# A change to a kernel

A Trainium2 kernel in Tile. Each change is traced through the code before it is run; then its result is given, and at the end why.

## The inputs

From the reference program:

~~~python
kernel_name = 'mk_adaln_d2_jaxref_r8_933be4'
~~~

The reference program's inputs, by name, type and shape:

~~~text
L0_attn_x: float32 [4, 1024, 128]
L0_attn_Wq: float32 [128, 128]
L0_attn_bq: float32 [128]
L0_attn_Wk: float32 [128, 128]
L0_attn_bk: float32 [128]
L0_attn_Wv: float32 [128, 128]
L0_attn_bv: float32 [128]
L0_attn_Wo: float32 [128, 128]
L0_attn_bo: float32 [128]
L0_ffn_gate_w: float32 [16, 128]
L0_ffn_gate_bias: float32 [16]
L0_ffn_w1: float32 [16, 64, 128]
L0_ffn_w2: float32 [16, 128, 64]
L0_ffn_w3: float32 [16, 64, 128]
L0_ffn_ws1: float32 [64, 128]
L0_ffn_ws2: float32 [128, 64]
L0_ffn_ws3: float32 [64, 128]
L0_c: float32 [4, 128]
L0_wmod: float32 [128, 768]
L1_attn_w_qkv: float32 [384, 128]
L1_attn_w_out: float32 [128, 128]
L1_ffn_wqkv: float32 [2, 128, 1536]
L1_ffn_q_scale: float32 [2, 64]
L1_ffn_k_scale: float32 [2, 64]
L1_ffn_wo: float32 [2, 512, 128]
L1_ffn_ln_g: float32 [2, 128]
L1_ffn_ln_b: float32 [2, 128]
L1_ffn_w1: float32 [2, 128, 682]
L1_ffn_b1: float32 [2, 682]
L1_ffn_w2: float32 [2, 341, 128]
L1_ffn_b2: float32 [2, 128]
L1_c: float32 [4, 128]
L1_wmod: float32 [128, 768]
~~~

## The kernel

This version passes the check below. Parts that the changes do not touch are left out, as marked.

~~~python
from contextlib import ExitStack
import numpy as np
import concourse.bass as bass
import concourse.tile as tile
from concourse import mybir
from concourse._compat import with_exitstack
from concourse.masks import make_identity
F32 = mybir.dt.float32
BF16 = mybir.dt.bfloat16
AF = mybir.ActivationFunctionType
ALU = mybir.AluOpType
AX = mybir.AxisListType
PSUM = bass.MemoryType.PSUM
P = 128
B, N, D = 4, 1024, 128
NT = N // P
BLK = 512
NB = N // BLK
NEG = -1.0e30
H0 = 16
E, INTER, TOPK, NG, TOPG = 16, 64, 4, 4, 2
PREFIX = 16
HEADS, DH, DEPTH = 8, 64, 2
HID = 341
CH = (128, 128, 85)
V_BO, V_LG, V_LB, V_B1, V_B2, V_END = 0, 1, 3, 5, 17, 19
C1_END = 1360
R_BQ, R_BV, R_GB, R_QK, R_END = 0, 128, 256, 272, 272 + 2 * 2 * DH
@with_exitstack
def adaln_blocks(ctx: ExitStack, tc: tile.TileContext, a: dict, out: bass.AP):
    nc = tc.nc
    pe, act, dve, pool = nc.tensor, nc.scalar, nc.vector, nc.gpsimd
    cp = ctx.enter_context(tc.tile_pool(name="const", bufs=1))
    res = ctx.enter_context(tc.tile_pool(name="res", bufs=1))
    def const(name, shape, dtype=F32):
        return cp.tile(shape, dtype, tag=name, name=name)
    def const0(name, shape):
        return c0.tile(shape, F32, tag=name, name=name)
    def bc(ap, shape):
        return ap.unsqueeze(len(ap.shape)).to_broadcast(shape)
    hp = ctx.enter_context(tc.tile_pool(name="hT", bufs=1))
    both = ctx.enter_context(ExitStack())
    pre = both.enter_context(tc.tile_pool(name="pre", bufs=1, side="right"))
    ctx0 = ctx.enter_context(ExitStack())
    c0 = ctx0.enter_context(tc.tile_pool(name="const0", bufs=1))
    xp = ctx0.enter_context(tc.tile_pool(name="xin", bufs=4))
    xin = []
    def load_x(b):
        t = xp.tile([P, NT, D], F32, tag="xin", name=f"xin{b}")
        nc.sync.dma_start(out=t, in_=a["x"][b * N : (b + 1) * N, :].rearrange("(t p) d -> p t d", p=P))
        xin.append(t)
# ... lines 52 to 60 left out
    cols = const("cols", [P, V_END])
# ... lines 62 to 69 left out
    ident = const("ident", [P, P])
# ... lines 71 to 73 left out
    nhalf = const("nhalf", [P, 4])
    pool.memset(nhalf, -0.5)
    xT = [res.tile([P, N], F32, tag=f"xT{b}", name=f"xT{b}") for b in range(B)]
    mods = []
    with tc.tile_pool(name="modps", bufs=2, space=PSUM) as mp:
        sc = const("sc", [P, 2, B])
        act.activation(sc, cT, AF.Silu)
        for blk in range(2):
            ps = mp.tile([P, 6, B], F32, tag="mod", name=f"modps{blk}")
# ... lines 83 to 88 left out
            for j in (2, 5):
                sgn = cp.tile([P, B], F32, tag=f"sgn{blk}{j}", name=f"sgn{blk}{j}")
                dve.tensor_scalar(sgn, m[:, j, :], 0.0, 2.0, ALU.is_ge, ALU.mult)
                mag = cp.tile([P, B], F32, tag=f"mag{blk}{j}", name=f"mag{blk}{j}")
                dve.tensor_scalar(mag, m[:, j, :], -1.0, None, ALU.mult)
                dve.tensor_tensor(mag, mag, m[:, j, :], ALU.max)
                dve.tensor_scalar(mag, mag, 0.25, None, ALU.max)
                dve.scalar_tensor_tensor(m[:, j, :], sgn, -1.0, mag, ALU.add, ALU.mult)
            mods.append(m)
    def ln_in(tp, src, wp, name):
        if src is not None:
            for i in range(4):
                pe.transpose(tp[:, i, :], src[:, i * P : (i + 1) * P], ident)
        st = wp.tile([P, 4, 6], F32, tag="st", name=f"st_{name}")
        mv = wp.tile([P, 4, 2], F32, tag="mv", name=f"mv_{name}")
        for i in range(4):
            dve.bn_stats(st[:, i, :], tp[:, i, :])
        for i in range(4):
            dve.bn_aggr(mv[:, i, :], st[:, i, :])
        xh = wp.tile([P, 4, D], F32, tag="xh", name=f"xh_{name}")
        dve.tensor_tensor(xh, tp, mv[:, :, 0:1].to_broadcast([P, 4, D]), ALU.subtract)
        rv = wp.tile([P, 4, 1], F32, tag="rv", name=f"rv_{name}")
        pool.tensor_scalar(rv, mv[:, :, 1:2], 1e-5, None, ALU.add)
        pool.tensor_tensor(rv, rv, nhalf[:, 0:4].unsqueeze(2), ALU.pow)
        pool.tensor_tensor(xh, xh, rv.to_broadcast([P, 4, D]), ALU.mult)
        return xh
    def ln_out(tq, xh, dst, scale, bias):
        for i in range(4):
            pe.transpose(tq[:, i * P : (i + 1) * P], xh[:, i, :], ident)
        act.activation(dst, tq, AF.Identity, bias=bias, scale=scale)
    m = mods[0]
    hT = [hp.tile([P, N], F32, tag=f"hT{b}", name=f"hT{b}") for b in range(B)]
    wgate = const0("wgate", [P, E])
    nc.sync.dma_start(out=wgate, in_=a["wgate"])
    tri = const0("tri", [P, NG * NG])
    nc.sync.dma_start(out=tri, in_=a["tri"].partition_broadcast(P))
    w1 = const0("w1", [P, E * INTER])
    nc.sync.dma_start(out=w1, in_=a["w1"])
    w3 = const0("w3", [P, E * INTER])
    nc.sync.dma_start(out=w3, in_=a["w3"])
# ... lines 129 to 143 left out
    with tc.tile_pool(name="mkp", bufs=1) as wp:
        mk32 = wp.tile([P, 2 * P + 64], F32, tag="mk32", name="mk32")
        nc.sync.dma_start(out=mk32, in_=a["masks"])
        dve.tensor_copy(mk, mk32)
        c32 = wp.tile([P, C1_END], F32, tag="c32", name="c32")
# ... lines 149 to 157 left out
    KB = 32
    W3 = 3 * KB
    NC = N // KB
    NG8 = B * NT
    hm32, hm64 = hx[:, 0:32], hx[:, 32:96]
    ps = both.enter_context(tc.tile_pool(name="ps", bufs=1, space=PSUM))
    kept1 = {}
    odd = []
    def of(b):
        return odd[0] if b % 2 else pre
    def queries(b, k):
        s = slice(k * BLK, (k + 1) * BLK)
        if k == 0:
            kept1[b, "q"] = of(b).tile([P, N], F32, tag="q", name=f"q1_{b}")
        qp = ps.tile([P, BLK], F32, tag="m", name=f"qp_{b}_{k}")
        pe.matmul(qp, lhsT=wqkv1[:, 0, :], rhs=hT[b][:, s], start=True, stop=True)
        act.activation(kept1[b, "q"][:, s], qp, AF.Copy, scale=scale1)
    def keys(b, k):
        s = slice(k * BLK, (k + 1) * BLK)
        if k == 0:
            kept1[b, "kx"] = of(b).tile([P, NC, 4, KB], F32, tag="kx", name=f"kx_{b}")
            kept1[b, "kg"] = of(b).tile([P, H0, PREFIX], F32, tag="kg", name=f"kg_{b}")
            kept1[b, "nmt"] = of(b).tile([P, N + 2 * KB], BF16, tag="nmt", name=f"nmt_{b}")
            pool.memset(kept1[b, "nmt"][:, N:], 0.0)
        kx, kg = kept1[b, "kx"], kept1[b, "kg"]
        kp = ps.tile([P, BLK], F32, tag="m", name=f"kp_{b}_{k}")
        pe.matmul(kp, lhsT=wqkv1[:, 1, :], rhs=hT[b][:, s], start=True, stop=True)
        kt = pre.tile([P, BLK], F32, tag="k", name=f"k1_{b}_{k}", bufs=2)
# ... lines 186 to 196 left out
    def prefix_values(b):
        hr = pre.tile([P, 8, PREFIX], F32, tag="hrg", name=f"hrg_{b}", bufs=2)
        pool.tensor_copy(hr, hT[b][:, 0:PREFIX].unsqueeze(1).to_broadcast([P, 8, PREFIX]))
        vp = ps.tile([P, D], F32, tag="m", name=f"vgp_{b}")
        pe.matmul(vp, lhsT=hr.rearrange("p h k -> p (h k)"), rhs=wqkv1[:, 2, :], start=True, stop=True)
        vg = pre.tile([P, 2, 64], F32, tag="vg", name=f"vg_{b}", bufs=2)
        dve.tensor_tensor(vg, vp.rearrange("p (g c) -> p g c", g=2), hm64.unsqueeze(1).to_broadcast([P, 2, 64]), ALU.mult)
        kept1[b, "vg"] = vg
    def scores(b, t):
        nt = f"{b}_{t}"
        q1, kx, kg = kept1[b, "q"], kept1[b, "kx"], kept1[b, "kg"]
        S = [ps.tile([P, 512], F32, tag="s", name=f"s_{nt}_{j}", bufs=4) for j in range(4)]
# ... lines 209 to 226 left out
        mx = pre.tile([P, H0], F32, tag="mx", name=f"mx_{nt}", bufs=3)
        for j in range(4):
            dve.tensor_reduce(mx[:, 4 * j : 4 * j + 4], sv[j], AX.X, ALU.max, negate=True)
        nm = pre.tile([P, 4, 2, H0], BF16, tag="nm", name=f"nm_{nt}", bufs=3)
# ... lines 231 to 234 left out
    def maxima(b, t):
        nm, S = kept1[b, t, "nm"]
        tp = S[:, 448:512].bitcast(BF16)
        pe.transpose(tp, nm.rearrange("p r l h -> p (r l h)"), identb)
        act.copy(kept1[b, "nmt"][:, t * P : (t + 1) * P], tp)
# ... lines 240 to 242 left out
    with (
        tc.tile_pool(name="b0d", bufs=2, space=bass.MemoryType.DRAM) as dr,
        tc.tile_pool(name="b0c", bufs=1) as wc,
        tc.tile_pool(name="b0r", bufs=1) as wr,
        tc.tile_pool(name="b0b", bufs=2) as wb,
        tc.tile_pool(name="b0", bufs=3) as wp,
        tc.manual_schedule(engines={mybir.EngineType.PE}),
    ):
        kept = {}
        def mid(name, shape=(P, BLK)):
            return ps.tile(list(shape), F32, tag="t", name=name, bufs=2)
        def blk(k):
            return slice(k * BLK, (k + 1) * BLK)
        def norm0(b, k):
            kept[b, k, "xh"] = ln_in(xin[b][:, 4 * k : 4 * k + 4, :], None, wp, f"h0_{b}_{k}")
        def features(b, k):
            tp = mid(f"xtr_{b}_{k}")
            for i in range(4):
                pe.transpose(tp[:, i * P : (i + 1) * P], xin[b][:, 4 * k + i, :], ident)
            act.copy(xT[b][:, blk(k)], tp)
        def norm_in(b, k, nm):
            kept[b, k, "xh"] = ln_in(mid(f"in_{nm}_{b}_{k}", (P, 4, D)), xT[b][:, blk(k)], wp, f"{nm}_{b}_{k}")
        def norm_out(b, k, nm, mm, jscale, jbias):
            ln_out(mid(f"out_{nm}_{b}_{k}"), kept.pop((b, k, "xh")), hT[b][:, blk(k)], mm[:, jscale, b : b + 1], mm[:, jbias, b : b + 1])
        def qv(b, k, half):
            nm = f"{b}_{k}"
            if half == 0:
                q = kept[b, k, "q"] = wp.tile([P, 4, D], F32, tag="q", name=f"q_{nm}")
                v = kept[b, k, "v"] = wp.tile([P, 4, D + 1], F32, tag="v", name=f"v_{nm}")
# ... lines 272 to 283 left out
            red = wp.tile([P, 4 * H0], F32, tag="red", name=f"red_{nm}")
# ... lines 285 to 287 left out
            sm = wp.tile([P, 4 * H0], F32, tag="sm", name=f"sm_{nm}")
# ... lines 289 to 291 left out
            ek = kept[b, k, "ek"] = wp.tile([P, 4, D], F32, tag="ek", bufs=2, name=f"ek_{nm}")
            act.activation(ek, q, AF.Exp)
        def context(b, k):
            if k == 0:
                kept[b, "qT"] = wb.tile([P, N], F32, tag="qT", name=f"qT0_{b}")
                kept[b, "ctx"] = ps.tile([P, D + 1], F32, tag="m", name=f"ctx_{b}")
# ... lines 298 to 306 left out
            rs = wp.tile([P, 1], F32, tag="rs", name=f"rs_{b}")
            dve.reciprocal(rs, cps[:, D : D + 1])
            cx = kept[b, "cx"] = wp.tile([P, H0, 8], F32, tag="cx", name=f"cx_{b}")
            dve.tensor_scalar(cx, cps[:, 0:D].rearrange("p (h e) -> p h e", e=8), rs, s_attn, ALU.mult, ALU.mult)
            dve.tensor_tensor(cx, cx, bc(hm16, [P, H0, 8]), ALU.mult)
        def turn_context(b):
            tp = mid(f"cxtr_{b}")
            pe.transpose(tp[:, 0:P], kept[b, "cx"].rearrange("p h e -> p (h e)"), ident)
            kept[b, "cxT"] = wp.tile([P, D], F32, tag="cxT", name=f"cxT_{b}")
            act.copy(kept[b, "cxT"], tp[:, 0:P])
        def join_context(b):
            mps = mid(f"mps_{b}")
            pe.matmul(mps[:, 0:D], lhsT=kept[b, "cxT"], rhs=wo0, start=True, stop=True)
            kept[b, "mo"] = wp.tile([P, D], F32, tag="mo", name=f"mo_{b}")
            act.copy(kept[b, "mo"], mps[:, 0:D])
        def attended(b, k):
            ops = mid(f"o0_{b}_{k}")
            pe.matmul(ops, lhsT=kept[b, "mo"], rhs=kept[b, "qT"][:, blk(k)], start=True, stop=True)
            og = wp.tile([P, BLK], F32, tag="og", bufs=2, name=f"og_{b}_{k}")
            act.activation(og, ops, AF.Identity, bias=gabo[:, b : b + 1], scale=m[:, 2, b : b + 1])
            pool.tensor_tensor(xT[b][:, blk(k)], xT[b][:, blk(k)], og, ALU.add)
        def group_rank(gm, nm):
            shape = [P, NT, NG, NG]
            own, other = gm.unsqueeze(3).to_broadcast(shape), gm.unsqueeze(2).to_broadcast(shape)
            eq, gt = wr.tile(shape, F32, tag="geq", name=f"geq_{nm}"), wr.tile(shape, F32, tag="ggt", name=f"ggt_{nm}")
# ... lines 332 to 337 left out
            r = wr.tile([P, NT, NG], F32, tag="rank", name=f"rank_{nm}")
            dve.tensor_reduce(r, gt, AX.X, ALU.add)
            return r
        run_ = [wr.tile([P, NT, 8 + E], F32, tag=f"run{i}", name=f"run{i}") for i in range(3)]
        for x in run_:
            pool.memset(x[:, :, 0:8], 0.0)
        def route(b):
# ... lines 345 to 347 left out
            so = wr.tile([P, NT, E], F32, tag="so", name=f"so_{b}")
            act.activation(so, lg, AF.Sigmoid)
            sb = wr.tile([P, NT, E], F32, tag="sb", name=f"sb_{b}")
            dve.tensor_tensor(sb, so, rows[:, R_GB : R_GB + E].unsqueeze(1).to_broadcast([P, NT, E]), ALU.add)
            gm = wr.tile([P, NT, NG], F32, tag="gm", name=f"gm_{b}")
# ... lines 353 to 355 left out
            pen = wr.tile([P, NT, NG], F32, tag="pen", name=f"pen_{b}")
# ... lines 357 to 361 left out
            top = wr.tile([P, NT, 8], F32, tag="top", name=f"top_{b}")
# ... lines 363 to 368 left out
            n = wr.tile([P, NT, 1], F32, tag="above", name=f"above_{b}")
# ... lines 370 to 375 left out
            cb = kept[b, "comb"] = wr.tile([P, NT, E], F32, tag="comb", name=f"comb{b}", bufs=2)
            dve.tensor_tensor(cb, sb, so, ALU.mult)
        def spread(b, k):
            tp = mid(f"combtr_{b}_{k}")
            for i in range(4):
                pe.transpose(tp[0:E, i * P : (i + 1) * P], kept[b, "comb"][:, 4 * k + i, :], ident)
            ct = wb.tile([E, BLK], F32, tag="ct", name=f"ct_{b}_{k}")
            act.copy(ct, tp[0:E, :])
            cd = dr.tile([E, BLK], F32, tag="cd", name=f"cd_{b}_{k}")
            nc.sync.dma_start(out=cd, in_=ct)
            cw = kept[b, k, "cw"] = wc.tile([P, E // 2, BLK], F32, tag="cw", name=f"cw_{b}_{k}", bufs=2)
            for e in range(E):
                j = e % 2 * INTER
                nc.sync.dma_start(out=cw[j : j + INTER, e // 2, :], in_=cd[e : e + 1, :].partition_broadcast(INTER))
        def shared_hidden(b):
            hh = []
            for i in range(2):
                h = ps.tile([P, BLK], F32, tag="s", name=f"hs{i}_{b}", bufs=4)
                for k in range(NB):
                    pe.matmul(h[k * INTER : (k + 1) * INTER, :], lhsT=ws13[:, i, :], rhs=hT[b][:, blk(k)], start=True, stop=True)
                hh.append(h)
            u = wp.tile([P, BLK], F32, tag="u", name=f"us_{b}")
            act.activation(u, hh[0], AF.Silu)
            g = kept[b, "gs"] = wb.tile([P, BLK], F32, tag="gs", name=f"gs_{b}")
            dve.tensor_tensor(g, u, hh[1], ALU.mult)
        def hidden(b, k, c):
            nm = f"{b}_{k}_{c}"
            hh = []
            for w in (w1, w3):
                h = ps.tile([P, BLK], F32, tag="s", name=f"h_{nm}", bufs=4)
                pe.matmul(h, lhsT=w[:, c * P : (c + 1) * P], rhs=hT[b][:, blk(k)], start=True, stop=True)
                hh.append(h)
            u = wp.tile([P, BLK], F32, tag="u", name=f"u_{nm}")
            act.activation(u, hh[0], AF.Silu)
            pool.tensor_tensor(u, u, kept[b, k, "cw"][:, c, :], ALU.mult)
            g = kept[b, k, c, "g"] = wp.tile([P, BLK], F32, tag="g", name=f"g_{nm}")
            dve.tensor_tensor(g, u, hh[1], ALU.mult)
        def mixed(b, k, c):
            if c == 0:
                kept[b, "y"] = ps.tile([P, BLK], F32, tag="o", name=f"y_{b}_{k}")
                at = slice(k * INTER, (k + 1) * INTER)
                pe.matmul(kept[b, "y"], lhsT=ws2[at, :], rhs=kept[b, "gs"][at, :], start=True, stop=False)
            y = kept[b, "y"]
            pe.matmul(y, lhsT=w2[:, c, :], rhs=kept.pop((b, k, c, "g")), start=False, stop=(c == E // 2 - 1))
            if c == E // 2 - 1:
                dve.scalar_tensor_tensor(xT[b][:, blk(k)], y, m[:, 5, b : b + 1], xT[b][:, blk(k)], ALU.mult, ALU.add)
        rest = (lambda: None,)
        def first(b):
            r = [(norm0, b, 0), (features, b, 0), (norm0, b, 1), (norm_out, b, 0, "h0", m, 1, 0), (features, b, 1)]
            r += [(qv, b, 0, 0), (norm_out, b, 1, "h0", m, 1, 0), (qv, b, 0, 1), (qv, b, 1, 0), (qv, b, 1, 1)]
            return r + [rest, rest, (context, b, 0), rest, (context, b, 1)]
        def second(b):
            r = [(turn_context, b), (join_context, b), (attended, b, 0), (attended, b, 1)]
            r += [rest, (norm_in, b, 0, "h1"), (norm_in, b, 1, "h1"), rest, rest]
            r += [(norm_out, b, 0, "h1", m, 4, 3), (norm_out, b, 1, "h1", m, 4, 3)]
            return r + [(route, b)]
        def third(b):
            mm = mods[1]
            r = [(norm_in, b, k, "h2") for k in range(NB)]
            return r + [(norm_out, b, k, "h2", mm, 1, 0) for k in range(NB)]
        def run(steps):
            for f, *args in steps:
                f(*args)
        def braid(*chains):
            out = []
            for i in range(max(lag + len(c) for lag, c in chains)):
                for lag, c in chains:
                    out += c[max(0, i - lag) : max(0, i - lag + 1)]
            return out
# ... lines 445 to 483 left out
    c1 = ctx.enter_context(tc.tile_pool(name="const1", bufs=1))
    def const1(name, shape):
        return c1.tile(shape, F32, tag=name, name=name)
    wl = []
    for l in range(DEPTH):
# ... lines 489 to 492 left out
        for j, r in enumerate(CH):
            nc.sync.dma_start(out=w[3][:r, j, :], in_=a["mw2"][l][j * P : j * P + r, :])
        wl.append(w)
    abs_ = [const1(f"ab_{l}", [P, 2, NT, 2, DH]) for l in range(DEPTH)]
    hsp = ctx.enter_context(tc.tile_pool(name="hs", bufs=2))
    hs = {}
    def shift(key, b, lo, hi):
        h = hs[key] = hsp.tile([P, hi - lo], F32, tag=f"hs{hi - lo}", name="hs_" + "_".join(map(str, key)))
        nc.sync.dma_start(out=h[0:64, :], in_=hT[b][0:64, lo:hi])
        if lo == 0:
            pool.memset(h[64:128, 0:1], 0.0)
            nc.sync.dma_start(out=h[64:128, 1:], in_=hT[b][64:128, 0 : hi - 1])
        else:
            nc.sync.dma_start(out=h[64:128, :], in_=hT[b][64:128, lo - 1 : hi - 1])
    def rotary(tab, ab, l):
        here = tc.keep_in_program_order
        qk0 = R_QK + l * 2 * DH
        for w in range(2):
            for half in range(2):
                to, of = slice(32 * half, 32 * half + 32), qk0 + w * DH + 32 - 32 * half
                here(pool.tensor_tensor(
                    ab[:, 1, :, w, to], tab[:, 1, :, w, to], rows[:, of : of + 32].unsqueeze(1).to_broadcast([P, NT, 32]), ALU.mult
                ))
            of = qk0 + w * DH
            here(pool.tensor_tensor(
                ab[:, 0, :, w, :], tab[:, 0, :, w, :], rows[:, of : of + DH].unsqueeze(1).to_broadcast([P, NT, DH]), ALU.mult
            ))
        for i in range(2):
            here(pool.tensor_scalar(ab[:, i, :, 0, :], ab[:, i, :, 0, :], 8.0, None, ALU.mult))
    m = mods[1]
    with (
        tc.tile_pool(name="w6o", bufs=1) as wo6,
        tc.tile_pool(name="w6b", bufs=2) as wb,
        tc.tile_pool(name="w6", bufs=3) as wp,
        tc.manual_schedule(engines={mybir.EngineType.PE}),
    ):
        odd.append(wo6)
        tab = wb.tile([P, 2, NT, 2, DH], F32, tag="tab", name="tab", bufs=1)
        nc.sync.dma_start(out=tab, in_=a["tab"])
        def values(b, t):
            hr = wp.tile([P, 4, 4, KB], F32, tag="hr", name=f"hr_{b}_{t}")
            pool.tensor_copy(hr, hT[b][:, t * P : (t + 1) * P].rearrange("p (c k) -> p c k", k=KB).unsqueeze(2).to_broadcast([P, 4, 4, KB]))
            vp = ps.tile([P, 4, D], F32, tag="m", name=f"vp_{b}_{t}")
            for c in range(4):
                pe.matmul(vp[:, c, :], lhsT=hr[:, c].rearrange("p h k -> p (h k)"), rhs=wqkv1[:, 2, :], start=True, stop=True)
            v = wp.tile([P, 16, 32], F32, tag="vb", name=f"vb_{b}_{t}", bufs=4)
            dve.tensor_tensor(v, vp.rearrange("p c (j e) -> p (c j) e", e=32), hm32.unsqueeze(1).to_broadcast([P, 16, 32]), ALU.mult)
            kept1[b, t, "v"] = v
        def weights(b, t, js):
            nt = f"{b}_{t}"
            q1, kx, nmt = kept1[b, "q"], kept1[b, "kx"], kept1[b, "nmt"]
            T = {}
            for j in js:
                rw = slice(32 * j, 32 * j + 32)
                T[j] = ps.tile([P, 4, W3], F32, tag="t", name=f"t_{nt}_{j}", bufs=2)
# ... lines 548 to 560 left out
            for j in js:
                pt = wp.tile([P, 4, W3], F32, tag="pt", name=f"pt_{nt}_{j}", bufs=14)
                act.activation(pt, T[j], AF.Exp)
                kept1[b, t, "p", j] = pt
        def prefix(b, t):
            s = slice(t * P, (t + 1) * P)
            q1, kg, nmt = kept1[b, "q"], kept1[b, "kg"], kept1[b, "nmt"]
            G = kept1.pop("go", None)
            if G is None:
                G = ps.tile([P, 4, P], F32, tag="o", name=f"o_{b}_{t}_x")
            G = G[:, 2:4, :]
# ... lines 572 to 576 left out
            pg = wp.tile([P, 2, P], F32, tag="pg", name=f"pg_{b}_{t}")
            act.activation(pg, G, AF.Exp)
            kept1[b, t, "pg"] = pg
        def outputs(b, t):
            O = ps.tile([P, 4, P], F32, tag="o", name=f"o_{b}_{t}")
# ... lines 582 to 599 left out
            if t % 4 == 0:
                kept1[b, t // 4, "os"] = wb.tile([P, BLK], F32, tag="os", name=f"os_{b}_{t}")
            os = kept1[b, t // 4, "os"]
            rs = wp.tile([P, P], F32, tag="rs", name=f"rs_{b}_{t}")
            dve.reciprocal(rs, O[:, 1, :])
            dve.tensor_tensor(os[:, (t % 4) * P : (t % 4 + 1) * P], O[:, 0, :], rs, ALU.mult)
        def project_out(b, k):
            s = slice(k * BLK, (k + 1) * BLK)
            yp = ps.tile([P, BLK], F32, tag="m", name=f"y1_{b}_{k}")
            pe.matmul(yp, lhsT=wout1, rhs=kept1[b, k, "os"], start=True, stop=True)
            dve.scalar_tensor_tensor(xT[b][:, s], yp, mods[1][:, 2, b : b + 1], xT[b][:, s], ALU.mult, ALU.add)
        def tokens(b, k, nm):
            tp = ps.tile([P, BLK], F32, tag="m", name=f"in_{nm}_{b}_{k}")
            for i in range(4):
                pe.transpose(tp[:, i * P : (i + 1) * P], xT[b][:, k * BLK + i * P : k * BLK + (i + 1) * P], ident)
            xt = wb.tile([P, 4, D], F32, tag="xt", name=f"xt_{nm}_{b}_{k}", bufs=1)
            act.copy(xt.rearrange("p i d -> p (i d)"), tp)
            kept1[b, k, "xh"] = ln_in(xt, None, wb, f"{nm}_{b}_{k}")
        def normed(b, k, nm):
            j = 1 if nm == "h2" else 4
            tq = ps.tile([P, BLK], F32, tag="m", name=f"out_{nm}_{b}_{k}")
            ln_out(tq, kept1.pop((b, k, "xh")), hT[b][:, k * BLK : (k + 1) * BLK], m[:, j, b : b + 1], m[:, j - 1, b : b + 1])
            if k == NB - 1 and b < 2 and nm == "h3":
                shift((0, b), b, 0, N)
        def when(g, f, *args):
            if 0 <= g < NG8:
                f(*divmod(g, NT), *args)
# ... lines 627 to 653 left out
    yT = hT
    with (
        tc.tile_pool(name="p8s", bufs=2, space=PSUM) as pS,
        tc.tile_pool(name="p8m", bufs=6, space=PSUM) as pM,
        tc.tile_pool(name="w8b", bufs=2) as wb,
        tc.tile_pool(name="w8", bufs=3) as wp,
        tc.manual_schedule(engines={mybir.EngineType.PE}),
    ):
        kept = {}
        def project(l, b, t, w):
            nt = f"{l}_{b}_{t}_{w}"
            if w == 0:
                kept[l, b, t, "ss"] = wp.tile([P, 2, HEADS], F32, tag="ss", name=f"ss_{nt}", bufs=5)
            ps = pM.tile([P, BLK], F32, tag="mid", name=f"qk_{nt}")
            pe.matmul(ps, lhsT=hs[l, b][:, t * P : (t + 1) * P], rhs=wl[l][0][:, w, :], start=True, stop=True)
            ph = ps.rearrange("p (h e) -> p h e", e=DH)
            sq = wp.tile([P, HEADS, DH], F32, tag="sq", name=f"sq_{nt}", bufs=2)
            act.activation(sq, ph, AF.Square)
            co = wp.tile([P, HEADS, DH], F32, tag=f"co{w}", name=f"co_{nt}")
            dve.tensor_tensor(co, ph, abs_[l][:, 0, t, w, :].unsqueeze(1).to_broadcast([P, HEADS, DH]), ALU.mult)
            si = wp.tile([P, HEADS, DH], F32, tag="si", name=f"si_{nt}", bufs=2)
            ex = bass.AP(tensor=ps.tensor, offset=ps.offset + 32, ap=[ps.ap[0], [DH, HEADS], [-32, 2], [1, 32]])
            sn = abs_[l][:, 1, t, w, :].rearrange("p (i e) -> p i e", i=2).unsqueeze(1).to_broadcast([P, HEADS, 2, 32])
            dve.tensor_tensor(si.rearrange("p h (i e) -> p h i e", i=2), ex, sn, ALU.mult)
            ss = kept[l, b, t, "ss"]
            dve.tensor_reduce(ss[:, w, :], sq, AX.X, ALU.add)
            if w == 1:
                pool.tensor_scalar(ss, ss, 1.0e-24, None, ALU.max)
                pool.tensor_tensor(ss, ss, nhalf[:, 0:2].unsqueeze(2).to_broadcast([P, 2, HEADS]), ALU.pow)
            pool.tensor_tensor(co, co, si, ALU.add)
            if w == 1:
                pool.tensor_tensor(co, co, bc(ss[:, 1, :], [P, HEADS, DH]), ALU.mult)
            kept[l, b, t, "co", w] = co
        def turn(l, b, t, w):
            nt = f"{l}_{b}_{t}_{w}"
            co = kept.pop((l, b, t, "co", w)).rearrange("p h e -> p (h e)")
            tp = pM.tile([P, 4, P], F32, tag="mid", name=f"qktr_{nt}")
            for i in range(4):
                pe.transpose(tp[:, i, :], co[:, i * P : (i + 1) * P], ident)
            if w == 0:
                kept[l, b, t, "q"] = wp.tile([P, 4, P], F32, tag="qT", name=f"qT_{nt}")
                act.copy(kept[l, b, t, "q"], tp)
                return
            if t == 0:
                kept[l, b, "k"] = wb.tile([P, 4, 64 + N], F32, tag="kT", name=f"kT_{nt}", bufs=1)
                pool.memset(kept[l, b, "k"][:, :, 0:64], 0.0)
            dve.tensor_copy(kept[l, b, "k"][:, :, 64 + t * P : 64 + (t + 1) * P], tp)
        def values(l, b, t):
            nt = f"{l}_{b}_{t}"
            ps = pM.tile([P, BLK], F32, tag="mid", name=f"v_{nt}")
            pe.matmul(ps, lhsT=hs[l, b][:, t * P : (t + 1) * P], rhs=wl[l][0][:, 2, :], start=True, stop=True)
            v = wp.tile([P, HEADS, DH + 1], F32, tag="v", name=f"vs_{nt}")
            pool.memset(v[:, :, DH : DH + 1], 1.0)
            act.copy(v[:, :, 0:DH], ps.rearrange("p (h e) -> p h e", e=DH))
            ve = wp.tile([P, HEADS, DH + 1], F32, tag="ve", name=f"ve_{nt}")
# ... lines 709 to 714 left out
        def scores(l, b, t):
            nt = f"{l}_{b}_{t}"
            q, k = kept[l, b, t, "q"], kept[l, b, "k"]
            S = [pS.tile([P, 4, P], F32, tag="s", name=f"s_{nt}_{j}") for j in range(2)]
# ... lines 719 to 731 left out
            mx = wp.tile([P, 2, 4], F32, tag="mx", name=f"mx_{nt}")
# ... lines 733 to 736 left out
            for j in range(2):
                pr = wp.tile([P, 4, P], F32, tag="pr", name=f"pr_{nt}_{j}", bufs=4)
# ... lines 739 to 741 left out
        def flip(l, b, t, j):
            nt = f"{l}_{b}_{t}_{j}"
            pr = kept.pop((l, b, t, "pr", j))
            tp = pM.tile([P, 4, P], F32, tag="mid", name=f"ptr_{nt}")
            for c in range(4):
                pe.transpose(tp[:, c, :], pr[:, c, :], ident)
            pt = wp.tile([P, 4, P], F32, tag="pt", name=f"pt_{nt}", bufs=4)
            act.copy(pt, tp)
            kept[l, b, t, "pt", j] = pt
        def outputs(l, b, t, j):
            nt = f"{l}_{b}_{t}_{j}"
            pt = kept.pop((l, b, t, "pt", j))
            o = pM.tile([P, BLK], F32, tag="mid", name=f"o_{nt}")
# ... lines 755 to 759 left out
            rs = wp.tile([P, 4, 1], F32, tag="rs", name=f"rs_{nt}", bufs=4)
            dve.reciprocal(rs, o[:, :, DH : DH + 1])
            if j == 0:
                kept[l, b, t, "o"] = wp.tile([P, 4, 2, DH], F32, tag="on", name=f"on_{nt}", bufs=2)
            dve.tensor_tensor(kept[l, b, t, "o"][:, :, j, :], o[:, :, 0:DH], rs.to_broadcast([P, 4, DH]), ALU.mult)
        def back(l, b, t):
            nt = f"{l}_{b}_{t}"
            on = kept.pop((l, b, t, "o"))
            tp = pM.tile([P, 4, P], F32, tag="mid", name=f"otr_{nt}")
            for c in range(4):
                pe.transpose(tp[:, c, :], on[:, c, :, :].rearrange("p j e -> p (j e)"), ident)
            i = t % 4
            if i == 0:
                kept[l, b, t // 4, "os"] = wb.tile([P, 4, BLK], F32, tag="os", name=f"os_{nt}")
            act.copy(kept[l, b, t // 4, "os"][:, :, i * P : (i + 1) * P], tp)
        def project_out(l, b, k):
            s = slice(k * BLK, (k + 1) * BLK)
            os = kept[l, b, k, "os"]
            yp = pM.tile([P, BLK], F32, tag="mid", name=f"yp_{l}_{b}_{k}")
            for c in range(4):
                pe.matmul(yp, lhsT=wl[l][1][:, c, :], rhs=os[:, c, :], start=(c == 0), stop=(c == 3))
            dve.tensor_tensor(yT[b][:, s], yT[b][:, s], yp, ALU.add)
        def norm_in(b, k, src, key):
            tp = pM.tile([P, 4, D], F32, tag="mid", name=f"in_{key}_{b}_{k}")
            kept[key, b, k] = ln_in(tp, src, wp, f"{key}_{b}_{k}")
        def norm_out(b, k, dst, key, scale, bias):
            tq = pM.tile([P, BLK], F32, tag="mid", name=f"out_{key}_{b}_{k}")
            ln_out(tq, kept.pop((key, b, k)), dst, scale, bias)
        def after3(b, k, step):
            s = slice(k * BLK, (k + 1) * BLK)
            if step == 0:
                norm_in(b, k, xT[b][:, s], "h3")
            else:
                norm_out(b, k, yT[b][:, s], "h3", m[:, 4, b : b + 1], m[:, 3, b : b + 1])
        def mlp_shift(l, b, k):
            shift(("m", l, b, k), b, k * BLK, (k + 1) * BLK)
        def mlp_in(l, b, k):
            norm_in(b, k, hs["m", l, b, k], f"m{l}")
        def mlp_out(l, b, k):
            hn = kept["hn", b, k] = wp.tile([P, BLK], F32, tag="hn", name=f"hn{l}_{b}_{k}", bufs=2)
            norm_out(b, k, hn, f"m{l}", cols[:, V_LG + l : V_LG + l + 1], cols[:, V_LB + l : V_LB + l + 1])
        def mlp_gate(l, b, k):
            for j, r in enumerate(CH):
                nm = f"{l}_{b}_{k}_{j}"
                gp = pM.tile([P, BLK], F32, tag="mid", name=f"gm_{nm}")
                pe.matmul(gp[:r], lhsT=wl[l][2][:, HID + j * P : HID + j * P + r], rhs=kept["hn", b, k], start=True, stop=True)
                g = kept["ge", b, k, j] = wp.tile([P, BLK], F32, tag="ge", name=f"ge_{nm}")
                bg = V_B1 + 6 * l + 3 + j
                act.activation(g[:r], gp[:r], AF.Gelu, bias=cols[:r, bg : bg + 1])
        def mlp_up(l, b, k):
            for j, r in enumerate(CH):
                nm = f"{l}_{b}_{k}_{j}"
                ap = pM.tile([P, BLK], F32, tag="mid", name=f"a_{nm}")
                pe.matmul(ap[:r], lhsT=wl[l][2][:, j * P : j * P + r], rhs=kept["hn", b, k], start=True, stop=True)
                g, ba = kept["ge", b, k, j], V_B1 + 6 * l + j
                dve.scalar_tensor_tensor(g[:r], ap[:r], cols[:r, ba : ba + 1], g[:r], ALU.add, ALU.mult)
        def mlp_down(l, b, k):
            s = slice(k * BLK, (k + 1) * BLK)
            y = pM.tile([P, BLK], F32, tag="mid", name=f"ym{l}_{b}_{k}")
            for j, r in enumerate(CH):
                pe.matmul(y, lhsT=wl[l][3][:r, j, :], rhs=kept["ge", b, k, j][:r], start=(j == 0), stop=(j == 2))
            dve.scalar_tensor_tensor(yT[b][:, s], y, cols[:, V_B2 + l : V_B2 + l + 1], yT[b][:, s], ALU.add, ALU.add)
            if l == DEPTH - 1:
                dve.scalar_tensor_tensor(xT[b][:, s], yT[b][:, s], m[:, 5, b : b + 1], xT[b][:, s], ALU.mult, ALU.add)
        def write(b, k):
            tp = pM.tile([P, BLK], F32, tag="mid", name=f"otr_{b}_{k}")
            for i in range(4):
                pe.transpose(tp[:, i * P : (i + 1) * P], xT[b][:, k * BLK + i * P : k * BLK + (i + 1) * P], ident)
            o = wp.tile([P, 4, D], F32, tag="out", name=f"out_{b}_{k}", bufs=2)
            act.copy(o.rearrange("p t d -> p (t d)"), tp)
            r0 = b * N + k * BLK
            nc.sync.dma_start(out=out[r0 : r0 + BLK, :].rearrange("(t p) d -> p t d", p=P), in_=o)
        steps = {}
        def at(g, f, *args):
            steps.setdefault(g, []).append((f, args))
        last = B - 1
        for k in range(NB):
            at(k, after3, last, k, 0)
            at(2 + k, after3, last, k, 1)
        for l in range(DEPTH):
            for b in range(B):
                g = (l * B + b) * NT
                if (l, b) not in hs:
                    at(g - 4, shift, (l, b), b, 0, N)
                fast = l == DEPTH - 1 and b == last
                for k, f, later, sooner in (
                    (0, mlp_shift, 8, 7), (0, mlp_in, 9, 8), (0, mlp_out, 11, 9), (0, mlp_gate, 12, 9), (0, mlp_up, 13, 10),
                    (1, mlp_shift, 12, 11), (1, mlp_in, 13, 12), (0, mlp_down, 14, 12), (1, mlp_out, 15, 13),
                    (1, mlp_gate, 16, 13), (1, mlp_up, 17, 14), (1, mlp_down, 18, 15),
                ):
                    at(g + (sooner if fast else later), f, l, b, k)
                if l == DEPTH - 1:
                    at(g + (13 if fast else 16), write, b, 0)
                    at(g + (16 if fast else 20), write, b, 1)
        tiles = DEPTH * B * NT
        def when(g, f, *args):
            if 0 <= g < tiles:
                f(g // (B * NT), g // NT % B, g % NT, *args)
        for g in range(-2, tiles + 12):
# ... lines 859 to 872 left out
            f0 = g - 7 if g < tiles - 2 else g - 6
            if f0 % 4 == 0 and 0 <= f0 < tiles and g != tiles - 1:
                project_out(f0 // (B * NT), f0 // NT % B, f0 % NT // 4)
            for f, args in side[1:]:
                f(*args)
def _masks():
    p = np.arange(P)[:, None] % 64
    c = np.arange(P)[None, :]
    d = p - (c - 64)
    out = [p == c % 64, np.where((d >= 0) & (d <= 64), 0.0, NEG), np.full((P, 64), NEG)]
    return np.concatenate([x.astype(np.float32) for x in out], 1)
# ... lines 884 to 909 left out
def _own_head():
    p = np.arange(P)[:, None]
    return np.concatenate([p // n == np.arange(w)[None, :] // 8 for n, w in ((32, 32), (16, 64))], 1).astype(np.float32)
def _head_masks():
    p = np.arange(P)[:, None]
    parts = [p // 8 == np.arange(H0)[None, :], (p // 8) % 4 == np.arange(4)[None, :]]
    return np.concatenate(parts, 1).astype(np.float32)
def _tri():
    return (np.arange(NG)[None, :] < np.arange(NG)[:, None]).reshape(1, -1).astype(np.float32)
# ... lines 919 to 927 left out
    scale = base[None, :] ** power[:, None]
    scale = np.concatenate([scale, scale], -1)
# ... lines 930 to 938 left out
    cols = np.concatenate(
        [
            i["L0_attn_bo"].reshape(1, D),
            i["L1_ffn_ln_g"],
            i["L1_ffn_ln_b"],
            b1.reshape(DEPTH * 6, P),
# ... lines 945 to 982 left out
def kernel(**inputs):
# ... lines 984 to 987 left out
    aps = {
        k: nc.dram_tensor(f"in_{k}", list(v.shape), mybir.dt.from_np(v.dtype), kind="ExternalInput").ap() for k, v in arrays.items()
    }
    out = nc.dram_tensor("out_0", [B * N, D], F32, kind="ExternalOutput").ap()
# ... lines 992 to 996 left out
~~~

## The check

Each version is built for the chip and then run in the instruction-level simulator with its race detector on. The run must end, and the outputs must be finite and agree with the reference within bounds. A version can fail by a data race, a semaphore race, a deadlock, NaN or inf, wrong values, a read of memory that it has not written, or a refusal by the build. The simulator fills memory that was never written with NaN and refuses most reads of bytes that still belong to an earlier tile. Tile gives a tile its slot at its first write; tiles of one tag take their slots in the order in which the code first writes them, while other ready work may be reordered; a deadlock over slots is found when the kernel is built. The race detector takes semaphore waits and drains, with what follows from them, as order. Queue order serves between TensorE's matmuls and transposes, except in the row-tile case below; on another engine it does not order a compute instruction's write after an earlier compute instruction's read, whatever the distance. It also counts as data races, when nothing orders them, two engines on one PSUM bank and 32-partition quadrant, reads included; two matmuls from different row tiles of one tiling mode into one bank and quadrant; and two Pool instructions in which different Q7 cores both read or both write the same 16 partitions, the cores being counted from each operand's start partition. A wait on an engine's compute instruction covers its earlier compute instructions. Most reads of SBUF or PSUM bytes last written under another tensor's name are refused, padding included.

## Change 1, to the kernel above

~~~diff
--- before.py
+++ after.py
@@ -95,29 +95,36 @@
                 dve.tensor_scalar(mag, mag, 0.25, None, ALU.max)
                 dve.scalar_tensor_tensor(m[:, j, :], sgn, -1.0, mag, ALU.add, ALU.mult)
             mods.append(m)
-    def ln_in(tp, src, wp, name):
+    def ln_in(tp, src, wp, name, n=4):
         if src is not None:
             for i in range(4):
                 pe.transpose(tp[:, i, :], src[:, i * P : (i + 1) * P], ident)
-        st = wp.tile([P, 4, 6], F32, tag="st", name=f"st_{name}")
+        tps = tp if isinstance(tp, list) else [tp]
+        h, w = len(tps), D // len(tps)
+        st = wp.tile([P, 4, 2, 6], F32, tag="st", name=f"st_{name}")
         mv = wp.tile([P, 4, 2], F32, tag="mv", name=f"mv_{name}")
-        for i in range(4):
-            dve.bn_stats(st[:, i, :], tp[:, i, :])
-        for i in range(4):
-            dve.bn_aggr(mv[:, i, :], st[:, i, :])
+        for i in range(n):
+            for e in range(h):
+                dve.bn_stats(st[:, i, e, :], tps[e][:, i, :])
+        for i in range(n):
+            dve.bn_aggr(mv[:, i, :], st[:, i, 0:h])
         xh = wp.tile([P, 4, D], F32, tag="xh", name=f"xh_{name}")
-        dve.tensor_tensor(xh, tp, mv[:, :, 0:1].to_broadcast([P, 4, D]), ALU.subtract)
+        for e in range(h):
+            dve.tensor_tensor(xh[:, 0:n, e * w : (e + 1) * w], tps[e][:, 0:n], mv[:, 0:n, 0:1].to_broadcast([P, n, w]), ALU.subtract)
         rv = wp.tile([P, 4, 1], F32, tag="rv", name=f"rv_{name}")
-        pool.tensor_scalar(rv, mv[:, :, 1:2], 1e-5, None, ALU.add)
-        pool.tensor_tensor(rv, rv, nhalf[:, 0:4].unsqueeze(2), ALU.pow)
-        pool.tensor_tensor(xh, xh, rv.to_broadcast([P, 4, D]), ALU.mult)
+        pool.tensor_scalar(rv[:, 0:n], mv[:, 0:n, 1:2], 1e-5, None, ALU.add)
+        pool.tensor_tensor(rv[:, 0:n], rv[:, 0:n], nhalf[:, 0:n].unsqueeze(2), ALU.pow)
+        pool.tensor_tensor(xh[:, 0:n], xh[:, 0:n], rv[:, 0:n].to_broadcast([P, n, D]), ALU.mult)
         return xh
-    def ln_out(tq, xh, dst, scale, bias):
-        for i in range(4):
+    def ln_out(tq, xh, dst, scale, bias, n=4):
+        for i in range(n):
             pe.transpose(tq[:, i * P : (i + 1) * P], xh[:, i, :], ident)
-        act.activation(dst, tq, AF.Identity, bias=bias, scale=scale)
+        act.activation(dst, tq[:, 0 : n * P], AF.Identity, bias=bias, scale=scale)
     m = mods[0]
-    hT = [hp.tile([P, N], F32, tag=f"hT{b}", name=f"hT{b}") for b in range(B)]
+    hT0 = [hp.tile([P, 4 + N], F32, tag=f"hT{b}", name=f"hT{b}") for b in range(B)]
+    for x in hT0:
+        pool.memset(x[:, 0:4], 0.0)
+    hT = [x[:, 4:] for x in hT0]
     wgate = const0("wgate", [P, E])
     nc.sync.dma_start(out=wgate, in_=a["wgate"])
     tri = const0("tri", [P, NG * NG])
@@ -496,14 +503,10 @@
     abs_ = [const1(f"ab_{l}", [P, 2, NT, 2, DH]) for l in range(DEPTH)]
     hsp = ctx.enter_context(tc.tile_pool(name="hs", bufs=2))
     hs = {}
-    def shift(key, b, lo, hi):
-        h = hs[key] = hsp.tile([P, hi - lo], F32, tag=f"hs{hi - lo}", name="hs_" + "_".join(map(str, key)))
-        nc.sync.dma_start(out=h[0:64, :], in_=hT[b][0:64, lo:hi])
-        if lo == 0:
-            pool.memset(h[64:128, 0:1], 0.0)
-            nc.sync.dma_start(out=h[64:128, 1:], in_=hT[b][64:128, 0 : hi - 1])
-        else:
-            nc.sync.dma_start(out=h[64:128, :], in_=hT[b][64:128, lo - 1 : hi - 1])
+    def shift(l, b):
+        h = hs[l, b] = hsp.tile([P, N], F32, tag="hs", name=f"hs_{l}_{b}")
+        nc.sync.dma_start(out=h[0:64, :], in_=hT[b][0:64, :])
+        nc.sync.dma_start(out=h[64:128, :], in_=hT0[b][64:128, 3 : 3 + N])
     def rotary(tab, ab, l):
         here = tc.keep_in_program_order
         qk0 = R_QK + l * 2 * DH
@@ -620,7 +623,7 @@
             tq = ps.tile([P, BLK], F32, tag="m", name=f"out_{nm}_{b}_{k}")
             ln_out(tq, kept1.pop((b, k, "xh")), hT[b][:, k * BLK : (k + 1) * BLK], m[:, j, b : b + 1], m[:, j - 1, b : b + 1])
             if k == NB - 1 and b < 2 and nm == "h3":
-                shift((0, b), b, 0, N)
+                shift(0, b)
         def when(g, f, *args):
             if 0 <= g < NG8:
                 f(*divmod(g, NT), *args)
@@ -663,7 +666,7 @@
         def project(l, b, t, w):
             nt = f"{l}_{b}_{t}_{w}"
             if w == 0:
-                kept[l, b, t, "ss"] = wp.tile([P, 2, HEADS], F32, tag="ss", name=f"ss_{nt}", bufs=5)
+                kept[l, b, t, "ss"] = wp.tile([P, 2, HEADS], F32, tag="ss", name=f"ss_{nt}", bufs=4)
             ps = pM.tile([P, BLK], F32, tag="mid", name=f"qk_{nt}")
             pe.matmul(ps, lhsT=hs[l, b][:, t * P : (t + 1) * P], rhs=wl[l][0][:, w, :], start=True, stop=True)
             ph = ps.rearrange("p (h e) -> p h e", e=DH)
@@ -772,63 +775,67 @@
             if i == 0:
                 kept[l, b, t // 4, "os"] = wb.tile([P, 4, BLK], F32, tag="os", name=f"os_{nt}")
             act.copy(kept[l, b, t // 4, "os"][:, :, i * P : (i + 1) * P], tp)
-        def project_out(l, b, k):
-            s = slice(k * BLK, (k + 1) * BLK)
-            os = kept[l, b, k, "os"]
-            yp = pM.tile([P, BLK], F32, tag="mid", name=f"yp_{l}_{b}_{k}")
+        def project_out(l, b, lo, hi):
+            w, i = hi - lo, lo % BLK
+            os = kept[l, b, lo // BLK, "os"]
+            yp = pM.tile([P, BLK], F32, tag="mid", name=f"yp_{l}_{b}_{lo}")[:, 0:w]
             for c in range(4):
-                pe.matmul(yp, lhsT=wl[l][1][:, c, :], rhs=os[:, c, :], start=(c == 0), stop=(c == 3))
-            dve.tensor_tensor(yT[b][:, s], yT[b][:, s], yp, ALU.add)
-        def norm_in(b, k, src, key):
-            tp = pM.tile([P, 4, D], F32, tag="mid", name=f"in_{key}_{b}_{k}")
-            kept[key, b, k] = ln_in(tp, src, wp, f"{key}_{b}_{k}")
-        def norm_out(b, k, dst, key, scale, bias):
-            tq = pM.tile([P, BLK], F32, tag="mid", name=f"out_{key}_{b}_{k}")
-            ln_out(tq, kept.pop((key, b, k)), dst, scale, bias)
+                pe.matmul(yp, lhsT=wl[l][1][:, c, :], rhs=os[:, c, i : i + w], start=(c == 0), stop=(c == 3))
+            dve.tensor_tensor(yT[b][:, lo:hi], yT[b][:, lo:hi], yp, ALU.add)
         def after3(b, k, step):
             s = slice(k * BLK, (k + 1) * BLK)
             if step == 0:
-                norm_in(b, k, xT[b][:, s], "h3")
+                tp = pM.tile([P, 4, D], F32, tag="mid", name=f"in_h3_{b}_{k}")
+                kept["h3", b, k] = ln_in(tp, xT[b][:, s], wp, f"h3_{b}_{k}")
             else:
-                norm_out(b, k, yT[b][:, s], "h3", m[:, 4, b : b + 1], m[:, 3, b : b + 1])
-        def mlp_shift(l, b, k):
-            shift(("m", l, b, k), b, k * BLK, (k + 1) * BLK)
-        def mlp_in(l, b, k):
-            norm_in(b, k, hs["m", l, b, k], f"m{l}")
-        def mlp_out(l, b, k):
-            hn = kept["hn", b, k] = wp.tile([P, BLK], F32, tag="hn", name=f"hn{l}_{b}_{k}", bufs=2)
-            norm_out(b, k, hn, f"m{l}", cols[:, V_LG + l : V_LG + l + 1], cols[:, V_LB + l : V_LB + l + 1])
-        def mlp_gate(l, b, k):
+                tq = pM.tile([P, BLK], F32, tag="mid", name=f"out_h3_{b}_{k}")
+                ln_out(tq, kept.pop(("h3", b, k)), yT[b][:, s], m[:, 4, b : b + 1], m[:, 3, b : b + 1])
+        def mlp_in(l, b, lo, hi):
+            n = (hi - lo) // P
+            tp = [pM.tile([P, 4, 64], F32, tag="mid", name=f"in_m{l}_{b}_{lo}_{e}") for e in range(2)]
+            for i in range(n):
+                for e in range(2):
+                    rw, c = slice(64 * e, 64 * e + 64), 4 + lo + i * P - e
+                    pe.transpose(tp[e][:, i, :], hT0[b][rw, c : c + P], ident[rw, rw])
+            kept["m", b, lo] = ln_in(tp, None, wp, f"m{l}_{b}_{lo}", n=n)
+        def mlp_out(l, b, lo, hi):
+            hn = wp.tile([P, BLK], F32, tag="hn", name=f"hn{l}_{b}_{lo}", bufs=2)
+            kept["hn", b, lo] = hn[:, 0 : hi - lo]
+            tq = pM.tile([P, BLK], F32, tag="mid", name=f"out_m{l}_{b}_{lo}")
+            ln_out(tq, kept.pop(("m", b, lo)), kept["hn", b, lo], cols[:, V_LG + l : V_LG + l + 1], cols[:, V_LB + l : V_LB + l + 1], (hi - lo) // P)
+        def mlp_gate(l, b, lo, hi):
+            w = hi - lo
             for j, r in enumerate(CH):
-                nm = f"{l}_{b}_{k}_{j}"
-                gp = pM.tile([P, BLK], F32, tag="mid", name=f"gm_{nm}")
-                pe.matmul(gp[:r], lhsT=wl[l][2][:, HID + j * P : HID + j * P + r], rhs=kept["hn", b, k], start=True, stop=True)
-                g = kept["ge", b, k, j] = wp.tile([P, BLK], F32, tag="ge", name=f"ge_{nm}")
+                nm = f"{l}_{b}_{lo}_{j}"
+                gp = pM.tile([P, BLK], F32, tag="mid", name=f"gm_{nm}")[:r, 0:w]
+                pe.matmul(gp, lhsT=wl[l][2][:, HID + j * P : HID + j * P + r], rhs=kept["hn", b, lo], start=True, stop=True)
+                g = wp.tile([P, w], F32, tag=f"ge{w}", name=f"ge_{nm}", bufs=3 if w == BLK else 5)
+                g = kept["ge", b, lo, j] = g[:r]
                 bg = V_B1 + 6 * l + 3 + j
-                act.activation(g[:r], gp[:r], AF.Gelu, bias=cols[:r, bg : bg + 1])
-        def mlp_up(l, b, k):
+                act.activation(g, gp, AF.Gelu, bias=cols[:r, bg : bg + 1])
+        def mlp_up(l, b, lo, hi):
             for j, r in enumerate(CH):
-                nm = f"{l}_{b}_{k}_{j}"
-                ap = pM.tile([P, BLK], F32, tag="mid", name=f"a_{nm}")
-                pe.matmul(ap[:r], lhsT=wl[l][2][:, j * P : j * P + r], rhs=kept["hn", b, k], start=True, stop=True)
-                g, ba = kept["ge", b, k, j], V_B1 + 6 * l + j
-                dve.scalar_tensor_tensor(g[:r], ap[:r], cols[:r, ba : ba + 1], g[:r], ALU.add, ALU.mult)
-        def mlp_down(l, b, k):
-            s = slice(k * BLK, (k + 1) * BLK)
-            y = pM.tile([P, BLK], F32, tag="mid", name=f"ym{l}_{b}_{k}")
+                ap = pM.tile([P, BLK], F32, tag="mid", name=f"a_{l}_{b}_{lo}_{j}")[:r, 0 : hi - lo]
+                pe.matmul(ap, lhsT=wl[l][2][:, j * P : j * P + r], rhs=kept["hn", b, lo], start=True, stop=True)
+                g, ba = kept["ge", b, lo, j], V_B1 + 6 * l + j
+                dve.scalar_tensor_tensor(g, ap, cols[:r, ba : ba + 1], g, ALU.add, ALU.mult)
+        def mlp_down(l, b, lo, hi):
+            s = slice(lo, hi)
+            y = pM.tile([P, BLK], F32, tag="mid", name=f"ym{l}_{b}_{lo}")[:, 0 : hi - lo]
             for j, r in enumerate(CH):
-                pe.matmul(y, lhsT=wl[l][3][:r, j, :], rhs=kept["ge", b, k, j][:r], start=(j == 0), stop=(j == 2))
+                pe.matmul(y, lhsT=wl[l][3][:r, j, :], rhs=kept["ge", b, lo, j], start=(j == 0), stop=(j == 2))
             dve.scalar_tensor_tensor(yT[b][:, s], y, cols[:, V_B2 + l : V_B2 + l + 1], yT[b][:, s], ALU.add, ALU.add)
             if l == DEPTH - 1:
                 dve.scalar_tensor_tensor(xT[b][:, s], yT[b][:, s], m[:, 5, b : b + 1], xT[b][:, s], ALU.mult, ALU.add)
-        def write(b, k):
-            tp = pM.tile([P, BLK], F32, tag="mid", name=f"otr_{b}_{k}")
-            for i in range(4):
-                pe.transpose(tp[:, i * P : (i + 1) * P], xT[b][:, k * BLK + i * P : k * BLK + (i + 1) * P], ident)
-            o = wp.tile([P, 4, D], F32, tag="out", name=f"out_{b}_{k}", bufs=2)
-            act.copy(o.rearrange("p t d -> p (t d)"), tp)
-            r0 = b * N + k * BLK
-            nc.sync.dma_start(out=out[r0 : r0 + BLK, :].rearrange("(t p) d -> p t d", p=P), in_=o)
+        def write(l, b, lo, hi):
+            n = (hi - lo) // P
+            tp = pM.tile([P, BLK], F32, tag="mid", name=f"otr_{b}_{lo}")
+            for i in range(n):
+                pe.transpose(tp[:, i * P : (i + 1) * P], xT[b][:, lo + i * P : lo + (i + 1) * P], ident)
+            o = wp.tile([P, 4, D], F32, tag="out", name=f"out_{b}_{lo}", bufs=2)
+            act.copy(o[:, 0:n].rearrange("p t d -> p (t d)"), tp[:, 0 : n * P])
+            r0 = b * N
+            nc.sync.dma_start(out=out[r0 + lo : r0 + hi, :].rearrange("(t p) d -> p t d", p=P), in_=o[:, 0:n])
         steps = {}
         def at(g, f, *args):
             steps.setdefault(g, []).append((f, args))
@@ -840,22 +847,32 @@
             for b in range(B):
                 g = (l * B + b) * NT
                 if (l, b) not in hs:
-                    at(g - 4, shift, (l, b), b, 0, N)
-                fast = l == DEPTH - 1 and b == last
-                for k, f, later, sooner in (
-                    (0, mlp_shift, 8, 7), (0, mlp_in, 9, 8), (0, mlp_out, 11, 9), (0, mlp_gate, 12, 9), (0, mlp_up, 13, 10),
-                    (1, mlp_shift, 12, 11), (1, mlp_in, 13, 12), (0, mlp_down, 14, 12), (1, mlp_out, 15, 13),
-                    (1, mlp_gate, 16, 13), (1, mlp_up, 17, 14), (1, mlp_down, 18, 15),
+                    at(g - 4, shift, l, b)
+                if l == DEPTH - 1 and b == last:
+                    continue
+                for k, f, after in (
+                    (0, mlp_in, 9), (0, mlp_out, 11), (0, mlp_gate, 12), (0, mlp_up, 13), (1, mlp_in, 13), (0, mlp_down, 14),
+                    (1, mlp_out, 15), (1, mlp_gate, 16), (1, mlp_up, 17), (1, mlp_down, 18),
                 ):
-                    at(g + (sooner if fast else later), f, l, b, k)
+                    at(g + after, f, l, b, k * BLK, (k + 1) * BLK)
                 if l == DEPTH - 1:
-                    at(g + (13 if fast else 16), write, b, 0)
-                    at(g + (16 if fast else 20), write, b, 1)
+                    at(g + 16, write, l, b, 0, BLK)
+                    at(g + 20, write, l, b, BLK, N)
         tiles = DEPTH * B * NT
+        parts = ((0, BLK), (BLK, BLK + 2 * P), (BLK + 2 * P, N))
+        for g, fs in (
+            (-1, ((project_out, 0),)),
+            (0, ((mlp_in, 0), (project_out, 1))),
+            (1, ((mlp_out, 0), (mlp_in, 1), (mlp_gate, 0))),
+            (2, ((mlp_out, 1), (mlp_gate, 1), (project_out, 2), (mlp_up, 0), (mlp_in, 2), (mlp_down, 0), (mlp_up, 1), (mlp_out, 2))),
+            (3, ((mlp_gate, 2), (mlp_down, 1), (mlp_up, 2), (write, 0), (mlp_down, 2), (write, 1), (write, 2))),
+        ):
+            for f, i in fs:
+                at(tiles + g, f, DEPTH - 1, last, *parts[i])
         def when(g, f, *args):
             if 0 <= g < tiles:
                 f(g // (B * NT), g // NT % B, g % NT, *args)
-        for g in range(-2, tiles + 12):
+        for g in range(-2, tiles + 4):
             side = steps.get(g, [])
             when(g, scores)
             when(g + 2, project, 0)
@@ -870,9 +887,10 @@
             when(g - 2, outputs, 1)
             when(g, values)
             when(g - 3, back)
-            f0 = g - 7 if g < tiles - 2 else g - 6
-            if f0 % 4 == 0 and 0 <= f0 < tiles and g != tiles - 1:
-                project_out(f0 // (B * NT), f0 // NT % B, f0 % NT // 4)
+            f0 = g - 7
+            if f0 % 4 == 0 and 0 <= f0 < tiles - NT:
+                lo = f0 % NT * P
+                project_out(f0 // (B * NT), f0 // NT % B, lo, lo + BLK)
             for f, args in side[1:]:
                 f(*args)
 def _masks():
~~~

### Trace

1. The hunks, in order.
   - `ln_in` gains `n` and a list form of `tp`. `st` becomes `[P, 4, 2, 6]`, and `bn_aggr` reads `st[:, i, 0:h]`.
   - `ln_out` gains `n`.
   - `hT0` tiles are `[P, 4 + N]` with a Pool memset of columns 0:4, and `hT` is the view from column 4.
   - `shift(l, b)` uses one tag `hs`; the 512-wide form is gone.
   - The call in `normed` follows. `ss` goes from bufs 5 to 4.
   - `project_out`, the MLP functions and `write` take `lo, hi`. `mlp_in` transposes `hT0` directly in two 64-row halves into two `mid` banks. `ge` splits into tags `ge512` (3) and `ge256` (5).
   - The step table is rebuilt: a tail table for batch 3 of layer 1, the loop bound `tiles + 12` becomes `tiles + 4`, and `project_out` in the loop is limited to `f0 < tiles - NT`.

2. `ln_in`. With a plain `tp`, h = 1 and w = 128, so stats go to `st[:, i, 0, :]` and are read as `st[:, i, 0:1]`. With two halves, both [P, 6] records are written before `bn_aggr` reads `st[:, i, 0:2]`, each counting 64 elements, which together give the 128-wide mean and variance. With n = 2, rows 2 and 3 of `xh` and `rv` stay unwritten; `ln_out` reads `xh[:, i, :]` for i in range(n) only, and `tq[:, 0 : n * P]`. No unwritten read arises here.

3. Does the padded `hT` give the right shift? `h[64:128, j]` takes `hT0[64:128, 3 + j]`. For j = 0 that is column 3, written by `pool.memset(x[:, 0:4], 0.0)`; for j = 1 it is column 4, which is `hT` column 0. This matches the removed code. The view starts 16 bytes in, a multiple of the fp32 size.

4. `mlp_in` columns. For e = 0, c = 4 + lo + iP, the unshifted token. For e = 1, c = 3 + lo + iP, the token before. Part (512, 1024) reads `hT` column 511, so it must run before `mlp_down` on 0:512. The list has `(1, mlp_in, 13)` before `(0, mlp_down, 14)`. In the tail, part 1 is read at tiles+1 and part 2 at tiles+2 ahead of `(mlp_down, 0)`; `(mlp_down, 1)` comes at tiles+3. Column 767 is therefore also taken before its update.

5. Row tiles. The halves have K = 64, starting at rows 0 and 64, with `ident[rw, rw]` starting on the same rows. Would two row tiles hit one bank? `tp[0]` and `tp[1]` are separate tiles of tag `mid`, and PSUM tiles are padded to a bank, so they are in different banks. The Trainium skill's PSUM page names the collision of two row tiles as needing one bank and quadrant. A reuse of either bank waits for the DVE reads in `bn_stats` and the subtract.

6. `ss` with 4 slots: project of tile t is at step t-2, and its q factor is presumably consumed in scores at step t (those lines are left out). Tile t+4 is projected at step t+2. On that reading a slot is free by then, and nothing printed holds one longer.

7. `ge` slots. At 65 `mlp_gate` part 0 wants three `ge512`, held by batch 2's second block until its `mlp_down` at 48 + 18 = 66. PE meanwhile holds three of six `mid` banks, leaving three, and the later PE work up to that `mlp_down` needs no output of the waiting Gelu. `ge256`: parts 1 and 2 want six of five; the sixth waits for `mlp_down` part 1, which follows gate 2 on PE and needs only `mlp_up` 1 from step 66. There is no cycle.

8. `hn`, bufs 2: part 2's write in step 66 follows `mlp_up` 0, the last reader of part 0's slot. That closes too.

9. Space in the last phase: `hs512` leaves (-4 KiB), `ge256` enters (+5 KiB), `st` adds about 288 B, `hT` about 128 B, and `ss` gives back 64 B. Growth is about 1.3 KiB. The full total cannot be formed, since constant tiles and weights are among the left-out lines.

10. `project_out` in the tail. tiles = 2·4·8 = 64. Step 63: part 0 needs tiles 56 to 59, whose last `back` was at 62. Step 64: part 1 needs tiles 60 and 61, and `back` of 61 is at 64. Step 66: part 2 needs 62 and 63, and `back` of 63 is at 66. Only `side[1:]` is sure to come after `back`. Step 64 already holds batch 2's `mlp_gate` first and step 66 its `mlp_down`, so the tail entries are in `side[1:]`.

11. Does the shortened loop reach every scheduled step? `range(-2, tiles + 4)` ends at 67. Tail entries are at 63 to 67, all reached. The general entries for l = 1, b = 0: g = 32, last write at 52. For b = 1: g = 40, last at 60. For b = 2: g = (1·4 + 2)·8 = 48; `at(g + 16, write, l, b, 0, BLK)` is 64, reached, but `at(g + 20, write, l, b, BLK, N)` is 68. `steps.get(68)` is never called. The old bound `tiles + 12` covered it, with a last step of 75.

12. What is lost at 68? That `write` is the only store of output rows 2·1024 + 512 to 2·1024 + 1023. Batch 3's tail writes start at row 3072, and the printed end of the function, `f(*args)` followed by `def _masks()`, has no flush of remaining steps. The `xT[2]` columns 512:1024 are computed by `mlp_down` at 66, but never go out. `out` is an ExternalOutput with those 512 rows unwritten, so they hold the NaN fill of never-written memory. No instruction in the kernel reads them, so it is the output check that meets them.

13. Weighing. The dropped write is certain on every schedule. It changes no slot or wait that would stop the run. A refusal for space is possible but unproven, and the row-tiled transposes close by their separate banks. The forecast is that the version builds, runs to its end and shows NaN in 512 rows of batch 2 in the output. Finite wrong values would be the reading only if the output buffer started with finite contents.

Verdict before the run: it produces NaN or inf (chance of passing: 4 in 100).

### Result

The version produced NaN or inf.

~~~text
output 0 (4, 1024, 128): relative error nan (under 2e-2 is asked for); farthest at (2, 512, 0): nan for -19.219295501708984; 65536 of 524288 elements are not finite
~~~

## Trying a fix

Steps 11 and 12 found it: the NaN from (2, 512, 0) on, 65536 = 512 · 128 elements, is batch 2's `write` at step 68, beyond `range(-2, tiles + 4)`. Extending the bound by one reaches 68 and leaves every scheduled order alone.

~~~diff
--- before.py
+++ after.py
@@ -873,5 +873,5 @@
             if 0 <= g < tiles:
                 f(g // (B * NT), g // NT % B, g % NT, *args)
-        for g in range(-2, tiles + 4):
+        for g in range(-2, tiles + 5):
             side = steps.get(g, [])
             when(g, scores)
~~~

Step 68 holds that one `write`, after `mlp_down` at 66, and no later step is scheduled. The `when` guards and `f0 < tiles - NT` keep other printed work out. The original ran single-entry steps such as 72, so the left-out lines likely handle one. The write takes one more `mid` and `out` slot, whose earlier users finish independently. Space is unchanged. A finite value error hidden behind the NaN is the remaining risk. Chance of passing: 93 in 100.

The patched version passed the check.

The pass confirms that the store was the fault and that no value error was hidden behind the NaN; the patched version was not run on a chip. The patch cures the fault, since the store is now issued. It gives up one iteration of the shortened loop and adds no order between existing work. That the left-out lines take a single-entry step was a guess, which the pass bears out in the simulator.

## Why change 1 failed

The deciding rule comes from the code: a step runs only if its key lies in the loop's range, since `side = steps.get(g, [])` is the only printed reader of the table. Before the change the longer bound `tiles + 12` covered every key.

A chip would be harmed too, because no instruction writes those rows. They would hold whatever the buffer held before, perhaps finite (not run).

The trace in hindsight. The forecast before the first run was right, and step 11 decided it. The failing run reached the output comparison, so the build accepted the space growth of step 9 and the `ge` and `mid` slots of step 7 did not deadlock. The patched version's pass also settles the two-bank transposes of step 5 and the four `ss` slots of step 6 for the simulator, though not for the chip. Step 6 rested on left-out lines of `scores`, and said so; step 9 could not form the total for the same reason.

To carry over. When a change shortens a loop that draws its work from a table keyed by iteration, compute the largest key registered for every batch and layer, not only for the one whose schedule was rewritten, and compare it with the loop's last value.
